# A change to a kernel

A Trainium2 kernel in raw Bass. Each change is traced through the code before it is run; then its result is given, and at the end why.

## The inputs

From the reference program:

~~~python
kernel_name = 'mk_gnn_preln_d2_gnn_r8_f81a59'
~~~

The reference program's inputs, by name, type and shape:

~~~text
x: float32 [6250, 256]
src: int32 [100000]
dst: int32 [100000]
edge_attr_256: float32 [100000, 256]
L0_gnn_u: float32 [64, 256]
L0_gnn_Wq: float32 [256, 256]
L0_gnn_bq: float32 [256]
L0_gnn_Wk: float32 [256, 256]
L0_gnn_bk: float32 [256]
L0_gnn_Wv: float32 [256, 256]
L0_gnn_bv: float32 [256]
L0_gnn_Wo: float32 [256, 256]
L0_gnn_bo: float32 [256]
L0_gnn_W1: float32 [256, 768]
L0_gnn_b1: float32 [256]
L0_gnn_W2: float32 [256, 256]
L0_gnn_b2: float32 [256]
L1_gnn_W1: float32 [256, 256]
L1_gnn_b1: float32 [256]
L1_gnn_Wn: float32 [512, 256]
L1_gnn_bn: float32 [256]
L1_gnn_w_param: float32 [256]
L1_gnn_b_param: float32 [256]
~~~

## The kernel

This version passes the check below. Parts that the changes do not touch are left out, as marked.

~~~python
import itertools
from contextlib import ExitStack
import concourse.bass as bass
from concourse import mybir
F32, F16 = mybir.dt.float32, mybir.dt.float16
I32, I16 = mybir.dt.int32, mybir.dt.int16
ALU = mybir.AluOpType
ACT = mybir.ActivationFunctionType
AX = mybir.AxisListType.X
P = 128
N, E, D = 6250, 100000, 256
HEADS = 8
DH = D // HEADS
KD = D // P
WIN = 256
NW = -(-N // WIN)
CH = KD * WIN
NBLK = 2 * NW
# ... lines 19 to 23 left out
SORTS = G1 + GROUPS
# ... lines 25 to 39 left out
OHS = 12
QUAD = 4
# ... lines 42 to 51 left out
TREE_ATOM = SLOT_ATOM + -(-NWS // SLOTW)
# ... lines 53 to 55 left out
TURN_ATOM = FINAL_ATOM + 5
BIAS_ATOM = FINAL_ATOM + 9
ATOMS = FINAL_ATOM + 13
LAG = 5
LAST_STEP = 146
# ... lines 61 to 66 stand in the diff
EB = 4
EBLK = EB * P
EBLKS = -(-SPREAD * EG // EBLK)
ELAST = (SPREAD * EG - (EBLKS - 1) * EBLK) // EB
EARLY = 16
ETILES = EB * EBLKS
COPIES = 4
AROWS = NBLK * P
# ... lines 75 to 81 left out
XLOADS = 16 * CBODIES
# ... lines 83 to 88 left out
TAIL = N - (NBLK - 2) * P
VECS = ["bq", "bk", "bv", "bo", "b1", "lb1", "wp", "bp"]
class Chain:
    def __init__(self, eng, sem, base=0):
        self.eng, self.sem, self.base, self.n = eng, sem, base, 0
    def mark(self, ins):
        self.n += 1
        ins.then_inc(self.sem, 1)
    def sync(self):
        self.eng.wait_ge(self.sem, self.base + self.n)
    def do(self, ins):
        self.mark(ins)
        self.sync()
def gnn_program(nc, a, out):
    ctx = ExitStack()
    with ctx:
        def sb(name, shape, dt=F32):
            return ctx.enter_context(nc.sbuf_tensor(name, shape, dt))
        def sem(name):
            return ctx.enter_context(nc.semaphore(name))
        y0_dram = nc.dram_tensor("y0_scratch", (NW, P, CH), F32).ap()
# ... lines 110 to 115 stand in the diff
        store = sb("store", [P, (NW + 2 * CHB) * CH])
        oh = sb("oh", [P, CHB * CH])
        dist = sb("dist", [P, 2 * CH])
        msk = sb("msk", [P, NWS * COLS], F16)
        cum = sb("cum", [P, NWS * COLS], F16)
# ... lines 121 to 139 left out
        w1bT = sb("w1bT", [P, KD * D])
        w2T = sb("w2T", [P, KD * D])
        lw1 = sb("lw1", [P, KD, D])
        wn = sb("wn", [P, 2 * KD, D])
        b2bc = sb("b2bc", [P, D])
        bnbc = sb("bnbc", [P, D])
        ident = sb("ident", [P, P])
        tri = sb("tri", [P, P])
        ones = sb("ones", [P, P])
# ... lines 149 to 163 left out
        rwexp = sb("rwexp", [P, KD])
# ... lines 165 to 169 left out
        y9 = sb("y9", [P, KD, HEADS + 1])
        m9 = sb("m9", [HEADS + 1, D])
        st = sb("st", [P, NBLK, 6])
        mean = sb("mean", [P, NBLK])
        var = sb("var", [P, NBLK])
# ... lines 175 to 183 stand in the diff
        def slot2k(t, n):
            return t[:, n * CH:(n + 1) * CH]
        pre, ring = store[:, 0:NW * CH], store[:, NW * CH:]
        ohv = oh[:, 0:OHS * SW].rearrange("p (k n) -> p k n", n=SW)
        distv = dist[:, :].rearrange("p (k n) -> p k n", n=SW)
        ohr = oh[:, OHS * SW:].bitcast(F16).rearrange("p (b v n) -> p b v n", b=2, v=2)
        spare = store[:, RING * D:].bitcast(F16)
        tmov = spare[:, 0:2 * BATCH * TILES].rearrange("p (b n) -> p b n", b=2)
        after = RING * D + BATCH * TILES
# ... lines 193 to 217 left out
        at = [0]
        def area(size):
            at[0] += size
            return agg[:, at[0] - size:at[0]]
# ... lines 222 to 231 left out
        w1aT, w1cT, woT = slot2k(oh, 0), slot2k(oh, 1), slot2k(oh, 2)
        w9 = slot2k(dist, 0).rearrange("p (k n) -> p k n", k=2)
# ... lines 234 to 237 left out
        def vec(name, k):
            c = 2 * VECS.index(name) + k
            return vcol[:, c:c + 1]
# ... lines 241 to 252 left out
        s_ps, s_hs, s_fi = sem("s_prestore"), sem("s_htstore"), sem("s_foldin")
# ... lines 254 to 266 left out
        s_xl = [sem(f"s_xl{q}") for q in range(CHB)]
        s_xb, s_p1, s_t1, s_r, s_p2, s_x1, s_bn = (sem(n) for n in
                                                  ("s_xb", "s_p1", "s_t1", "s_r", "s_p2", "s_x1", "s_bn"))
        s_yl = [sem(f"s_yl{q}") for q in range(CHB)]
        s_ys = [sem(f"s_ys{q}") for q in range(CHB)]
        s_gs = [sem(f"s_gs{q}") for q in range(CHB)]
        s_h2, s_y0, s_t2, s_h2T, s_p3, s_ht, s_sg, s_t3, s_gc = (sem(n) for n in
# ... lines 274 to 285 stand in the diff
                return 0.75
            if a < COUNT_ATOM:
                return 0.8
            if SLOT_ATOM <= a < TREE_ATOM:
# ... lines 290 to 305 left out
        STAGES = (range(0, G1), range(G1, SORTS))
        def steps(stage):
            for g in STAGES[stage]:
                for t in range(TILES):
                    yield g, t
            for t in range(TAILS):
                yield STAGES[stage][-1] + 1, t
        def jobs_at(stage, g, t):
            jobs = []
            if t < TAILS and g - 1 in STAGES[stage]:
                jobs.append((g - 1, TILES + t))
            if g in STAGES[stage]:
                jobs.append((g, t))
            return jobs
        ORDER = [job for stage in range(2) for g, t in steps(stage) for job in jobs_at(stage, g, t)]
        NTH = {job: n for n, job in enumerate(ORDER)}
        JOBS1 = G1 * JT
        def atoms_at(stage, g, t):
# ... lines 324 to 329 stand in the diff
            return 16 * sum(TB if b % BEATS < BEATS - 1 else TILES - TB * (BEATS - 1) for b in range(beat % SLOTS, beat + 1, SLOTS))
        def load_starts(p):
            return p == TILES or p % LOADS == 0
        def load_of(g, p):
            stop = next(n for n in range(p + 1, JT + 1) if n in (TILES, JT) or n % LOADS == 0)
            return slice(g % 2 * JW + p, g % 2 * JW + stop)
        def table(g, n, width):
            at = g % 2 * width + n
            return slice(at, at + 1)
# ... lines 339 to 351 left out
        K = slice(0, KP)
        @block.sync
        def _(sp):
            whole = (EBLKS - 1) * EBLK
            sp.dma_start(raw_src[0:EBLKS - 1, :], a["src"][0:whole].rearrange("(r f) -> r f", r=EBLKS - 1)).then_inc(s_src, 16)
            sp.dma_start(raw_src[EBLKS - 1:EBLKS, 0:ELAST * EB], a["src"][whole:SPREAD * EG].unsqueeze(0)).then_inc(s_src, 16)
# ... lines 358 to 364 left out
            for n, key in enumerate(("src", "dst")):
# ... lines 366 to 369 left out
            for n, name in enumerate(VECS):
                sp.dma_start(vrow[2 * n:2 * n + 2, :], a[name].rearrange("(k p) -> k p", k=2)).then_inc(s_vec, 16)
            def x_rows(n):
                at, sem_of = slot2k(ring, n % CHB).rearrange("p (j f) -> p j f", j=2), s_xl[n % CHB]
                if n == NW - 1:
                    sp.dma_start(at[0:TAIL, 0, :], a["x"][N - TAIL:N, :]).then_inc(sem_of, 16)
                else:
                    sp.dma_start(at, a["x"][n * WIN:(n + 1) * WIN, :].rearrange("(j p) f -> p j f", p=P)).then_inc(sem_of, 16)
# ... lines 378 to 384 left out
            sp.dma_start(wn[:, :, :], a["wn"].rearrange("(k p) f -> p k f", p=P)).then_inc(s_w3, 16)
            sp.dma_start(b2bc[:, :], a["b2"].partition_broadcast(P)).then_inc(s_w3, 16)
            sp.dma_start(bnbc[:, :], a["bn"].partition_broadcast(P)).then_inc(s_w3, 16)
# ... lines 388 to 412 left out
            for r in range(COPIES):
                for n in range(sum(FILLS[:r]), sum(FILLS[:r + 1])):
                    sp.dma_start(agg[:, n * CH:(n + 1) * CH].rearrange("p (j f) -> p j f", j=2),
# ... lines 416 to 427 left out
            def y0_store(n):
                sp.wait_ge(s_y0, n + 1)
                sp.dma_start(y0_dram[n], agg[:, n * CH:(n + 1) * CH]).then_inc(s_ys[n % CHB], 16)
            def ht_store(n):
                sp.wait_ge(s_ht, n + 1)
                sp.dma_start(ht_dram[n], pre[:, n * CH:(n + 1) * CH]).then_inc(s_hs, 16)
            def g_store(n):
                sp.wait_ge(s_gc, n + 1)
                sp.dma_start(g_chunks[n], slot2k(ring, CHB + n % CHB).rearrange("p (j f) -> p j f", j=2)).then_inc(s_gs[n % CHB], 16)
            for n in range(NW + 3):
                if n < NW:
                    y0_store(n)
                if 1 <= n <= NW:
# ... lines 441 to 448 stand in the diff
                else:
                    sp.wait_ge(s_fy2, n - LASTS + 1)
                at = pre[:, n * CH:(n + 1) * CH].rearrange("p (j f) -> p j f", j=2)
                if n == NW - 1:
                    sp.dma_start(out[N - TAIL:N, :], at[0:TAIL, 0, :]).then_inc(s_fs, 16)
                else:
                    sp.dma_start(out[n * WIN:(n + 1) * WIN, :].rearrange("(j p) f -> p j f", p=P), at).then_inc(s_fs, 16)
# ... lines 456 to 462 stand in the diff
            for n in range(NW - 2 * CHB - 4, NW):
                result(n)
            sp.wait_ge(s_fs, 16 * NW)
        @block.gpsimd
        def _(gp):
            gp.memset(zeros, 0.0).then_inc(s_zt, 1)
            gp.iota(rows0[0:KP, :], pattern=[[0, G1], [1, COLS]], base=0, channel_multiplier=COLS).then_inc(s_gi, 1)
            gp.iota(dec_a[:, :], pattern=[[1, 2 * P]], base=0, channel_multiplier=0).then_inc(s_gi, 1)
            gp.iota(dec_b[:, 0:2], pattern=[[P, 2]], base=0, channel_multiplier=1).then_inc(s_gi, 1)
            gp.memset(ones[:, :], 1.0).then_inc(s_gi, 1)
            gp.memset(zr[:, :], 0.0).then_inc(s_gi, 1)
            gp.wait_ge(s_gi, 5)
            gp.affine_select(out=tri[:, :], in_=ones[:, :], compare_op=ALU.is_gt, fill=0.0, base=0,
                             pattern=[[1, P]], channel_multiplier=-1).then_inc(s_gi, 1)
            gp.affine_select(out=ident[:, :], in_=ones[:, :], compare_op=ALU.is_equal, fill=0.0, base=0,
                             pattern=[[1, P]], channel_multiplier=-1).then_inc(s_gi, 1)
            for t in range(ETILES):
                b, j, r = t // EB, t % EB, copy_of(t)
                if j == 0:
                    gp.wait_ge(s_ix, b + 1)
                if j % 2 == 0:
                    gp.wait_ge(s_mg, t // 2 + 1)
                if nth_on_copy(t) == 0:
                    gp.wait_ge(s_zf[r], 16)
                else:
                    gp.wait_ge(s_sa[r], 16 * nth_on_copy(t))
                gp.indirect_dma_start(out=aggc_dram[r][:, :], out_offset=bass.IndirectOffsetOnAxis(ap=idx1[:, b, j:j + 1], axis=0),
                                      in_=merged[:, t // 2 % MSLOTS, (t % 2) * D:(t % 2 + 1) * D], in_offset=None,
                                      compute_op=ALU.add).then_inc(s_sa[r], 16)
            for r in range(COPIES):
                gp.wait_ge(s_sa[r], 16 * sum(copy_of(t) == r for t in range(ETILES)))
            gp.sem_inc(s_z, 1)
            gp.wait_ge(s_a1, 2 + NW)
            gp.wait_ge(s_ps, 16 * NW)
            def fold_piece(to, by, n):
                into, off = (aggc_dram[r].rearrange("(p c) f -> p (c f)", p=P)[:, n * PIECE:(n + 1) * PIECE] for r in (to, by))
                gp.dma_start(into, off, accum_op=ALU.add).then_inc(s_fa, 16)
            def gathers(table_dram, g):
                gp.wait_ge(s_dec, g + 1)
                stage = 0 if g < G1 else 1
                for t in range(TILES):
                    at, done = g * TILES + t, 0
                    old_g, old_t = divmod(at - RING, TILES)
                    if at >= RING and old_g in STAGES[stage]:
                        done = NTH[old_g, old_t + TAILS] + 1
                    old = beat_of(g, t) - SLOTS
                    if t % TB == 0 and old // BEATS in STAGES[stage]:
                        done = max(done, NTH[old // BEATS, old % BEATS * TB] + 1)
                    if done:
                        gp.wait_ge(s_mm, done)
                    gp.indirect_dma_start(out=store[:, at % RING * D:(at % RING + 1) * D], out_offset=None, in_=table_dram,
# ... lines 514 to 516 left out
                    if t % 8 == 7 and g < 2 and n < PIECES:
                        if g and n == 0:
                            gp.wait_ge(s_fa, 16 * PIECES)
# ... lines 520 to 522 left out
            def clear(n):
                gp.wait_ge(s_ys[n % CHB], 16 * (n // CHB) + 16)
                gp.memset(agg[:, n * CH:(n + 1) * CH], 0.0).then_inc(s_z2, 1)
            for n in range(NW):
                gp.wait_ge(s_h2, n + 1)
                at = agg[:, n * CH:(n + 1) * CH]
                gp.tensor_tensor(at, at, slot2k(ring, n % CHB), ALU.add).then_inc(s_y0, 1)
# ... lines 530 to 533 left out
            for q in range(CHB):
                gp.wait_ge(s_gs[q], 16 * CBODIES)
            gp.wait_ge(s_hs, 16 * NW)
            for g in range(G1, SORTS):
                gathers(g_dram[:, :], g)
# ... lines 539 to 549 stand in the diff
        @block.scalar
        def _(act):
            act.wait_ge(s_zt, 1)
            for r in range(2):
                act.dma_start(aggc_dram[r].rearrange("(p c e) f -> p c (e f)", p=P, c=5),
                              zeros.unsqueeze(1).to_broadcast([P, 5, 10 * D])).then_inc(s_zf[r], 16)
# ... lines 556 to 562 left out
            for r in range(2, COPIES):
                act.dma_start(aggc_dram[r].rearrange("(p c e) f -> p c (e f)", p=P, c=5),
                              zeros.unsqueeze(1).to_broadcast([P, 5, 10 * D])).then_inc(s_zf[r], 16)
            def weights_ready():
                for n, (dst, src) in enumerate(((w1aT, pt[0]), (w1bT, pt[2]), (w1cT, pt[3]), (w2T, pS), (woT, pt[0]))):
                    act.wait_ge(s_wt, n + 1)
                    act.copy(dst[:, 0:CH] if n in (0, 2, 4) else dst[:, :], src[:, :]).then_inc(s_wtc, 1)
                act.wait_ge(s_vc, 1)
                act.activation(wexp[:, :], vcol[:, 2 * VECS.index("wp"):2 * VECS.index("wp") + 2], ACT.Exp).then_inc(s_we, 1)
            def norm_relu(n):
                act.wait_ge(s_xl[n % CHB], XLOADS + 16 * (n // CHB) + 16)
                xq = slot2k(ring, n % CHB)
                for j in range(2):
                    k = n * 2 + j
                    r = act.activation(xq[:, j * D:(j + 1) * D], xq[:, j * D:(j + 1) * D], ACT.Relu,
                                       bias=nmr[:, k:k + 1], scale=rstd[:, k:k + 1])
                r.then_inc(s_h, 1)
            def h_out(n):
                act.wait_ge(s_tp, n + CHB + 1)
                act.copy(slot2k(ring, CHB + n % 2), pt[0][:, :]).then_inc(s_hT, 1)
            def weights_out(n):
                act.wait_ge(s_wtr, n + 1)
                act.copy(w9[0:HEADS, n % 2, :], pt[0][0:HEADS, 0:WIN]).then_inc(s_w9, 1)
            def pre_out(n):
# ... lines 587 to 590 left out
                for m in range(KD):
                    r = act.activation(pre[:, n * CH + m * WIN:n * CH + (m + 1) * WIN], pt[2 + n % 2][:, m * WIN:(m + 1) * WIN],
                                       ACT.Identity, bias=vec("b1", m))
                r.then_inc(s_pv, 1)
            def merged_out(h):
# ... lines 596 to 599 left out
                act.copy(merged[:, h % MSLOTS, :], (pA, pB)[h % 2][:, :]).then_inc(s_mg, 1)
            for b in range(EBLKS):
# ... lines 602 to 604 left out
                if b == FIRST - 1:
                    act.wait_ge(s_var, 1)
                    act.activation(rstd[:, :], var[:, :], ACT.Sqrt).then_inc(s_sq, 1)
# ... lines 608 to 626 left out
            def distances(q):
                for n in range(QUAD * q, min(QUAD * q + QUAD, len(ORDER))):
                    g, p = ORDER[n]
                    if p == 0:
                        act.wait_ge(s_nl, 2 * g + 2)
                    if n >= 2 * QUAD:
                        act.wait_ge(s_oh, n - 2 * QUAD + 1)
                    r = act.activation(distv[:, n % (2 * QUAD), :], iota1[:, :], ACT.Abs, bias=nloc_all[:, table(g, p, JT)])
                r.then_inc(s_abs, 1)
            def onehots(q):
                act.wait_ge(s_abs, q + 1)
                for n in range(QUAD * q, min(QUAD * q + QUAD, len(ORDER))):
# ... lines 639 to 649 stand in the diff
            folded = aggc_dram[1].rearrange("(c j p) f -> c p j f", p=P, j=2)
            def fold_load(n):
                if n >= FSLOTS:
                    act.wait_ge(s_fi, n - FSLOTS + 1)
                act.dma_start(fold[n % FSLOTS].rearrange("p (j f) -> p j f", j=2), folded[n]).then_inc(s_fc[n % FSLOTS], 16)
            def fold_out(n):
                act.wait_ge(s_ft, n + 1)
                act.copy(agg[:, n * CH:(n + 1) * CH], (pA, pB)[n % 2][:, :]).then_inc(s_fe, 1)
# ... lines 658 to 661 left out
            for n in range(NW + 2):
# ... lines 663 to 670 left out
                act.activation(slot2k(ring, CHB + n % CHB), pre[:, n * CH:(n + 1) * CH], ACT.Relu).then_inc(s_r, 1)
            act.wait_ge(s_var, 2)
            act.activation(rstd[:, :], var[:, :], ACT.Sqrt).then_inc(s_sq, 1)
            act.wait_ge(s_ln, 2)
            def norm_relu2(n):
# ... lines 676 to 678 left out
                for k in range(2 * n, 2 * n + 2):
                    r = act.activation(slot2k(ring, n % CHB)[:, k % 2 * D:(k % 2 + 1) * D], agg[:, k * D:(k + 1) * D],
                                       ACT.Relu, bias=nmr[:, k:k + 1], scale=rstd[:, k:k + 1])
                r.then_inc(s_h2, 1)
            act.activation(warm, wexp[0:1, 0:1], ACT.Sigmoid)
            for n in range(3):
                norm_relu2(n)
            for n in range(NW):
# ... lines 687 to 691 left out
                for m in range(KD):
                    r = act.activation(slot2k(dist, n % 2)[:, m * WIN:(m + 1) * WIN], pre[:, n * CH + m * WIN:n * CH + (m + 1) * WIN],
                                       ACT.Sigmoid, bias=vec("bp", m), scale=wexp[:, m:m + 1])
                r.then_inc(s_sg, 1)
            act.wait_ge(s_t3, NW)
            stage_onehots(JOBS1 // QUAD, -(-len(ORDER) // QUAD))
            def logs(n):
                act.wait_ge(s_v4, n + 1)
                t, u = slot2k(ring, n % CHB), slot2k(oh, n % CHB)
                act.activation(u, t, ACT.Ln, bias=1.0, scale=-1.0).then_inc(s_cl, 1)
# ... lines 702 to 714 stand in the diff
                at = slice(i * 2 * CHB, (i + 1) * 2 * CHB)
                act.activation(var[:, at], var[:, at], ACT.Sqrt).then_inc(s_nq, 1)
            for n in range(NW):
                logs(n)
# ... lines 719 to 725 left out
            act.wait_ge(s_nr, CBODIES)
            for n in range(LASTS, NW):
                for j in range(2):
                    at = agg[:, n * CH + j * D:n * CH + (j + 1) * D]
                    r = act.activation(at, at, ACT.Relu, scale=rstd[:, 2 * n + j:2 * n + j + 1])
                r.then_inc(s_o2, 1)
        @block.vector
        def _(dve):
            def ts(o, i, a1, a2, o0, o1=None):
                return dve.tensor_scalar(o, i, a1, a2, o0, o1) if o1 is not None else dve.tensor_scalar(o, i, a1, a2, o0)
            pc = Chain(dve, s_p)
            pc.mark(dve.memset(maskh[:, :, :], 0.0))
            pc.mark(dve.memset(slot2k(dist, 0), 1.0))
            pc.sync()
            for k in range(KD):
                for r in range(P // DH):
                    pc.mark(dve.memset(maskh[r * DH:(r + 1) * DH, k, k * (P // DH) + r:k * (P // DH) + r + 1], 1.0))
            dve.wait_ge(s_gi, CONSTS)
            pc.mark(dve.tensor_copy(iota1[:, :], dec_a[:, 0:SW]))
            pc.mark(dve.tensor_copy(iota2[:, :, :], dec_a[:, 0:JT].unsqueeze(2).to_broadcast([P, JT, 2])))
            pc.mark(dve.tensor_copy(iotac[:, :], dec_b[:, 0:2]))
            pc.mark(ts(low[:, :], tri[:, :], -1.0, 1.0, ALU.mult, ALU.add))
            pc.mark(dve.tensor_copy(ident16[:, :], ident[:, :]))
            pc.mark(ts(trash[:, :], dec_b[:, 0:1], float(N), None, ALU.add))
            pc.do(dve.memset(src_rows, float(N + P)))
            dve.wait_ge(s_src, 32)
            held = ELAST * EB
            pc.mark(dve.tensor_copy(src_rows[0:EBLKS, 0:held], raw_src[0:EBLKS, 0:held]))
            pc.mark(dve.tensor_copy(src_rows[0:EBLKS - 1, held:], raw_src[0:EBLKS - 1, held:]))
# ... lines 755 to 757 left out
            pc.do(dve.tensor_copy(scol[:, :, :], pS[:, 0:ETILES].rearrange("p (j b) -> p j b", j=EB)))
            pc.mark(ts(dcol[:, :, :], scol[:, :, :], trash[:, :], None, ALU.subtract))
            pc.do(ts(key16[:, :, :], scol[:, :, :], float(KEY0), None, ALU.add))
            pc.do(dve.tensor_copy(skey[:, :, :], key16.bitcast(F16)[:, :, :]))
            dve.sem_inc(s_scol, 1)
            dve.wait_ge(s_keys, 32)
            pc.do(ts(part_a[K, :], sort_keys[K, :], 7, None, ALU.logical_shift_right))
            pc.do(dve.tensor_copy(win[K, :], part_a[K, :]))
            pc.do(ts(v2i[K, :], sort_keys[K, :], float(KEY0), None, ALU.add))
            half = G1 * COLS
            pc.mark(ts(v1i[K, 0:half], rows0[K, :], float(KEY0), None, ALU.add))
            pc.do(ts(v1i[K, half:], keys[K, 0:GROUPS * COLS], float(KEY0), None, ALU.add))
            def weights_ready():
# ... lines 771 to 774 left out
                for n, (w, bias, dst) in enumerate(((wk_raw, "bk", k8), (wv_raw, "bv", v8))):
                    for k in range(KD):
                        pc.mark(dve.tensor_tensor(dot[:, k, :], w[:, k, :], u_bc, ALU.mult))
                    pc.sync()
                    pc.do(dve.tensor_reduce(kv[:, n, :], dot, AX, ALU.add))
                    c = 2 * VECS.index(bias)
                    pc.do(dve.tensor_tensor(kv[:, n, :], kv[:, n, :], vcol[:, c:c + 2], ALU.add))
                    for k in range(KD):
                        pc.mark(ts(dst[:, k, :], maskh[:, k, :], kv[:, n, k:k + 1], None, ALU.mult))
# ... lines 784 to 798 left out
                dve.tensor_copy(m9[:, :], pt[2][0:HEADS + 1, 0:D]).then_inc(s_mc, 1)
# ... lines 800 to 822 left out
            def rank_atom(sig, chain, n):
                do = chain.mark
# ... lines 825 to 857 left out
                elif n == PLACE_ATOM + 8:
                    ts(w2c[:, :], w2c[:, :], float(SW), float(SW), ALU.mult, ALU.subtract).then_inc(s_w2, 1)
# ... lines 860 to 863 left out
                elif n < SPLIT_ATOM:
                    to, count, by = ((0, 12, 24), (12, 12, 24), (0, 12, 12), (0, 6, 6), (0, 3, 3), (0, 1, 48), (1, 1, 1), (0, 1, 1))[n - TREE_ATOM]
# ... lines 866 to 903 left out
            def final_atom(sig, n):
                w128 = pR[:, 128:128 + JT]
                if n == 0:
                    dve.wait_ge(s_offr, sig + 1)
                    dve.scalar_tensor_tensor(out=jobtile, in0=w128, scalar=-1.0 / SW, in1=dec_a[:, 0:JT],
                                             op0=ALU.mult, op1=ALU.add).then_inc(s_lag, 1)
                    ts(off_all[:, sig % 2 * JW:sig % 2 * JW + JT], pR[0:1, 128:128 + JT], float(D // SW), None, ALU.mult)
                elif n == 1:
# ... lines 912 to 915 left out
                    ts(lagr[:, :], jobtile[0:1, :], float(sig * TILES), None, ALU.add).then_inc(s_lag, 1)
                elif n == 2:
                    dve.wait_ge(s_lag, 4 * sig + 2)
                    ts(lagr[:, :], lagr[:, :], RING - 1, None, ALU.bitwise_and).then_inc(s_lag, 1)
                elif n == 3:
# ... lines 921 to 924 left out
                    ts(slot_all[:, sig % 2 * JW:sig % 2 * JW + JT], lagr[:, :], 8, None, ALU.logical_shift_left).then_inc(s_lag, 1)
                elif n == 4:
                    dve.wait_ge(s_code, 2 * sig + 1)
                    base = (SPREAD + sig) * EG if sig < G1 else 0
                    ts(idx_all[:, sig % 2 * TILES:(sig % 2 + 1) * TILES], codei[:, :], float(base - KEY0), float(base),
                       ALU.add, ALU.max).then_inc(s_dec, 1)
                    dve.wait_ge(s_code, 2 * sig + 2)
                    ts(nodes, node16i, float(KEY0), None, ALU.subtract).then_inc(s_node, 1)
# ... lines 933 to 949 left out
            def add_job(g, p):
# ... lines 951 to 961 left out
                to = agg[:, bass.ds(off, D)]
                if n:
                    dve.wait_ge(s_acc, n)
                dve.tensor_tensor(to, pt[n % TB][:, 0:D], to, ALU.add).wait_op(s_mm, n + 1, "sem-ge").then_inc(s_acc, 1)
# ... lines 966 to 987 left out
            def first_rows(b):
                dve.wait_ge(s_same, b + 1)
                dve.scalar_tensor_tensor(out=firsts[:, :, b], in0=seen[:, :, b], scalar=1.5, in1=dcol[:, :, b],
                                         op0=ALU.is_lt, op1=ALU.mult).then_inc(s_first, 1)
            def targets(b):
                dve.wait_ge(s_first, b + 1)
                ts(idx1[:, b, :], firsts[:, :, b], trash[:, :], None, ALU.add).then_inc(s_ix, 1)
            def stats(n):
                dve.wait_ge(s_xl[n % CHB], 16 * (n // CHB) + 16)
# ... lines 997 to 999 left out
            def scores(n):
                dve.wait_ge(s_sc, n + 1)
                sc, d = soft[:, 2, n % 2, :].rearrange("p (j h) -> p j h", j=2), soft[:, 0, n % 2, :]
                dve.scalar_tensor_tensor(out=sc, in0=pt[0][:, 0:2 * HEADS].rearrange("p (j h) -> p j h", j=2),
                                         scalar=float(DH) ** -0.5, in1=sbias[:, :, :], op0=ALU.mult, op1=ALU.add).then_inc(s_scv, 1)
                dve.wait_ge(s_scv, n + 2)
                dve.tensor_tensor(d, soft[:, 2, n % 2, :], soft[:, 2, n % 2, :], ALU.subtract).then_inc(s_d, 1)
            def weights(n):
                dve.wait_ge(s_e, n + 1)
                dve.reciprocal(soft[:, 2, n % 2, :], soft[:, 1, n % 2, :]).then_inc(s_po, 1)
                dve.wait_ge(s_po, n + 1)
                dve.tensor_tensor(soft[:, 1, n % 2, :], soft[:, 1, n % 2, :], soft[:, 2, n % 2, :], ALU.mult).then_inc(s_wg, 1)
# ... lines 1012 to 1040 left out
            def fold_in(n):
                dve.wait_ge(s_fc[n % FSLOTS], loads_before(n % FSLOTS) + 16 * (n // FSLOTS + 1))
                at = agg[:, n * CH:(n + 1) * CH]
                dve.tensor_tensor(at, fold[n % FSLOTS], at, ALU.add).then_inc(s_fi, 1)
            def add_sums(n):
# ... lines 1046 to 1048 left out
                dve.tensor_tensor(pc_, pt[n % 2][:, :], pc_, ALU.add).then_inc(s_t1, 1)
# ... lines 1050 to 1053 left out
            for n in range(NW):
# ... lines 1055 to 1059 left out
                xq = slot2k(ring, q)
                x2 = xq.rearrange("p (j f) -> p j f", j=2)
                dve.wait_ge(s_xl[q], 2 * XLOADS + 16 * (n // CHB) + 16)
                dve.tensor_tensor(x2, x2, b2bc[:, :].unsqueeze(1).to_broadcast([P, 2, D]), ALU.add).then_inc(s_xb, 1)
                dve.wait_ge(s_xb, n + 1)
                dve.wait_ge(s_p2, n + 1)
                dve.tensor_tensor(agg[:, n * CH:(n + 1) * CH], pt[2 + n % 2][:, :], xq, ALU.add).then_inc(s_x1, 1)
                dve.wait_ge(s_x1, n + 1)
                for k in range(2 * n, 2 * n + 2):
                    r = dve.bn_stats(st[:, k, :], agg[:, k * D:(k + 1) * D])
# ... lines 1070 to 1072 left out
            def h2_out(n):
                dve.wait_ge(s_t2, n + 1)
                dve.tensor_copy(slot2k(oh, n % CHB), pt[n % 2][:, :]).then_inc(s_h2T, 1)
            def ht_out(n):
                dve.wait_ge(s_p3, n + 1)
                for m in range(KD):
                    r = ts(pre[:, n * CH + m * WIN:n * CH + (m + 1) * WIN], pt[2 + n % 2][:, m * WIN:(m + 1) * WIN], vec("lb1", m), 0.0,
                           ALU.add, ALU.max)
                r.then_inc(s_ht, 1)
            def g_out(n):
# ... lines 1083 to 1085 left out
                dve.tensor_copy(slot2k(ring, CHB + n % CHB), (pA, pB)[n % 2][:, :]).then_inc(s_gc, 1)
# ... lines 1087 to 1089 left out
                ht_out(n)
                if n + 2 < NW:
                    h2_out(n + 2)
                if n:
                    g_out(n - 1)
# ... lines 1095 to 1100 stand in the diff
                dve.wait_ge(s_bm, n + 1)
                dve.wait_ge(s_ft, NW + n + 1)
                ts(slot2k(ring, q), sums_at[q][:, :], 1e-6, 0.9999999, ALU.max, ALU.min).then_inc(s_v4, 1)
# ... lines 1104 to 1142 stand in the diff
                if n + 2 < NW:
                    ratio(n + 2)
# ... lines 1145 to 1157 stand in the diff
            for n in range(LASTS, NW):
                dve.wait_ge(s_o2, n - LASTS + 1)
                at = pre[:, n * CH:(n + 1) * CH]
                dve.tensor_tensor(at, at, agg[:, n * CH:(n + 1) * CH], ALU.add).then_inc(s_fy2, 1)
        @block.tensor
        def _(pe):
            for s, n in ((s_tp, CHB), (s_scv, 1), (s_a1, 2),
                         (s_pv, 2), (s_bm, CHB), (s_bd, 2)):
                pe.sem_inc(s, n)
            def mm(o, l, r, start, stop, skip=False):
                return pe.matmul(o, l, r, start=start, stop=stop, skip_group_check=skip)
# ... lines 1169 to 1174 left out
            def weights_ready():
# ... lines 1176 to 1179 left out
                for n, (w, c0, p) in enumerate(((w1_raw, 0, pt[0]), (w1_raw, 2, pt[2]), (w1_raw, 4, pt[3]), (w2_raw, 0, pS),
                                                (wo_raw, 0, pt[0]))):
# ... lines 1182 to 1189 left out
                for b in range(KD):
                    for k in range(KD):
                        mm(pR[:, 384 + b * HEADS:384 + (b + 1) * HEADS], wq_raw[:, k, b * P:(b + 1) * P], k8[:, k, :], k == 0, k == 1)
                for k in range(KD):
                    r = mm(pR[:, 416:416 + HEADS], vec("bq", k).to_broadcast([P, P]), k8[:, k, :], k == 0, k == 1)
# ... lines 1195 to 1197 left out
                for b in range(KD):
                    for k in range(KD):
                        r = mm(pR[:, 448 + b * HEADS:448 + (b + 1) * HEADS], wT(woT, k, b), v8[:, k, :], k == 0, k == 1)
                r.then_inc(s_y, 1)
                pe.wait_ge(s_yc, 1)
                for b in range(KD):
                    r = mm(pt[2][0:HEADS + 1, 0:D], y9[:, b, :], wTk(w1cT, b), b == 0, b == 1)
                r.then_inc(s_m, 1)
            def rank_sums(sig):
                pe.wait_ge(s_cnt, sig + 1)
                mm(pR[0:KP, 0:NWS], tri[0:KP, 0:KP], cnt[0:KP, :], True, True)
                mm(pR[:, 64:64 + NWS], ones[0:KP, :], cnt[0:KP, :], True, True).then_inc(s_pre, 1)
# ... lines 1210 to 1212 left out
            def job_windows(alone):
                for j in range(2):
                    width = min(P, JT - j * P)
                    r = mm(pR[:, 128 + j * P:128 + j * P + width], w2c[:, j:j + 1].to_broadcast([P, P]), ident[:, 0:width],
# ... lines 1217 to 1222 left out
            def job_biases(sig):
                pe.wait_ge(s_pick, sig + 1)
                pe.wait_ge(s_node, 2 * sig + 2)
                mm(pR[:, 128:128 + JT], turned[:, 0, :], pick[:, 0, :], True, False, True)
                mm(pR[:, 128:128 + JT], turned[0:TREST, 1, :], pick[0:TREST, 1, :], False, False, True)
# ... lines 1228 to 1232 left out
            def close_slots():
                mm(pS[:, 0:BOTH], zr[:, 0:P], zr[:, :], False, True, True).then_inc(s_scat, 1)
# ... lines 1235 to 1267 left out
            def sum_rows(b):
                pe.wait_ge(s_el[b % ESLOTS], 16 * (b // ESLOTS + 1))
                pe.wait_ge(s_same, b + 1)
                for j in range(EB):
# ... lines 1272 to 1274 left out
                    r = mm((pA, pB)[h % 2][:, (j % 2) * D:(j % 2 + 1) * D], same[0:rows_of(b), b % QSLOTS, j, :],
# ... lines 1276 to 1278 left out
            def h_transpose(n):
                hq = slot2k(ring, n % CHB)
                pe.wait_ge(s_h, n + 1)
                pe.wait_ge(s_scv, n + 1)
                for j in range(2):
                    for k in range(KD):
                        r = pe.transpose(pt[0][:, k * WIN + j * P:k * WIN + (j + 1) * P], hq[:, j * D + k * P:j * D + (k + 1) * P],
                                         ident[:, :])
                r.then_inc(s_tp, 1)
            def weight_transpose(n):
# ... lines 1289 to 1292 left out
                for j in range(2):
                    r = pe.transpose(pt[0][0:HEADS, j * P:(j + 1) * P], soft[:, 1, n % 2, j * HEADS:(j + 1) * HEADS], ident[:, :])
                r.then_inc(s_wtr, 1)
            def h_product(n):
                hT = slot2k(ring, CHB + n % 2)
# ... lines 1298 to 1300 left out
                for m in range(KD):
                    for k in range(KD):
                        mm(pt[2 + n % 2][:, m * WIN:(m + 1) * WIN], wT(w1aT, k, m), hT[:, k * WIN:(k + 1) * WIN],
                           k == 0 and m == 0, False, True)
            def weighted(n):
                pe.wait_ge(s_w9, n + 1)
                for m in range(KD):
                    r = mm(pt[2 + n % 2][:, m * WIN:(m + 1) * WIN], m9[:, m * P:(m + 1) * P], w9[0:HEADS + 1, n % 2, :], False, m == 1, True)
                r.then_inc(s_a1, 1)
            def score_product(n):
                hT = slot2k(ring, CHB + n % 2)
                if n:
                    pe.wait_ge(s_w9, n)
                for j in range(2):
                    for k in range(KD):
                        r = mm(pt[0][:, j * HEADS:(j + 1) * HEADS], hT[:, k * WIN + j * P:k * WIN + (j + 1) * P], qk[:, k, :], k == 0, k == 1)
# ... lines 1317 to 1319 left out
            for b in range(EBLKS):
# ... lines 1321 to 1341 left out
                    weighted(n - 1)
                elif n is None and chunk_of(b - CSTEP) == NW - 1:
                    weighted(NW - 1)
                if n is not None:
# ... lines 1346 to 1351 stand in the diff
                if load_starts(p):
                    _, values = nc.values_load_multi_w_load_instructions(
                        slot_all[0:1, load_of(g, p)], [mybir.EngineType.PE], min_val=0, max_val=(RING - 1) * D,
                        skip_runtime_bounds_check_because="a number below 64 times 256")
                    slots.update(((g, p + i), v) for i, v in enumerate(values))
# ... lines 1357 to 1359 left out
                mm(pt[n % TB][:, 0:D], ohv[:, n % OHS, :], store[:, bass.ds(slot, D)], True, True
                   ).wait_op(s_oh, n + 1, "sem-ge").then_inc(s_mm, 1)
            def tiles(stage):
                for g, t in steps(stage):
                    for g_, p in jobs_at(stage, g, t):
                        if p == 0:
                            pe.wait_ge(s_off, g + 1)
                        if p < TILES and p % TB == 0:
# ... lines 1368 to 1373 stand in the diff
            tiles(0)
            def fold_transpose(n):
                pe.wait_ge(s_fi, n + 1)
                if n >= 2:
                    pe.wait_ge(s_fe, n - 1)
                for j in range(2):
                    for k in range(KD):
                        r = pe.transpose((pA, pB)[n % 2][:, k * WIN + j * P:k * WIN + (j + 1) * P],
                                         agg[:, n * CH + j * D + k * P:n * CH + j * D + (k + 1) * P], ident[:, :])
                r.then_inc(s_ft, 1)
            def sums_product(n):
# ... lines 1385 to 1387 left out
                for m in range(KD):
                    for k in range(KD):
                        r = mm(pt[n % 2][:, m * WIN:(m + 1) * WIN], wT(w1bT, k, m),
                               agg[:, n * CH + k * WIN:n * CH + (k + 1) * WIN], k == 0, k == 1)
# ... lines 1392 to 1396 left out
            for n in range(NW):
# ... lines 1398 to 1402 left out
                rT = slot2k(ring, CHB + n % CHB)
                if n >= 2:
                    pe.wait_ge(s_x1, n - 1)
                for j in range(2):
                    for k in range(KD):
                        r = mm(pt[2 + n % 2][:, j * D:(j + 1) * D], rT[:, k * WIN + j * P:k * WIN + (j + 1) * P], wTk(w2T, k), k == 0, k == 1)
                r.then_inc(s_p2, 1)
            pe.wait_ge(s_w3, 64)
            def h2_transpose(n):
                hq = slot2k(ring, n % CHB)
# ... lines 1413 to 1415 left out
                for j in range(2):
                    for k in range(KD):
                        r = pe.transpose(pt[n % 2][:, k * WIN + j * P:k * WIN + (j + 1) * P], hq[:, j * D + k * P:j * D + (k + 1) * P],
                                         ident[:, :])
                r.then_inc(s_t2, 1)
            def ht_product(n):
# ... lines 1422 to 1424 left out
                for m in range(KD):
                    for k in range(KD):
                        r = mm(pt[2 + n % 2][:, m * WIN:(m + 1) * WIN], lw1[:, k, m * P:(m + 1) * P],
                               slot2k(oh, n % CHB)[:, k * WIN:(k + 1) * WIN], k == 0, k == 1)
                r.then_inc(s_p3, 1)
            def g_transpose(n):
# ... lines 1431 to 1433 left out
                p, s = (pA, pB)[n % 2], slot2k(dist, n % 2)
                for j in range(2):
                    for k in range(KD):
                        r = pe.transpose(p[:, j * D + k * P:j * D + (k + 1) * P], s[:, k * WIN + j * P:k * WIN + (j + 1) * P], ident[:, :])
# ... lines 1438 to 1440 left out
            for n in range(NW):
                ht_product(n)
# ... lines 1443 to 1449 left out
            pe.wait_ge(s_acc, len(ORDER))
            def sums_transpose(n):
                if n >= CHB:
                    pe.wait_ge(s_v4, n - CHB + 1)
                for j in range(2):
                    for k in range(KD):
                        r = pe.transpose(sums_at[n % CHB][:, k * WIN + j * P:k * WIN + (j + 1) * P],
                                         agg[:, n * CH + j * D + k * P:n * CH + j * D + (k + 1) * P], ident[:, :])
# ... lines 1458 to 1472 stand in the diff
                if n + CHB - 2 < NW:
                    sums_transpose(n + CHB - 2)
                bundle_product(n)
_IN = {"x": "x", "src": "src", "dst": "dst", "edge_attr": "edge_attr_256", "u": "L0_gnn_u", "wq": "L0_gnn_Wq",
       "bq": "L0_gnn_bq", "wk": "L0_gnn_Wk", "bk": "L0_gnn_bk", "wv": "L0_gnn_Wv", "bv": "L0_gnn_bv",
       "wo": "L0_gnn_Wo", "bo": "L0_gnn_bo", "w1": "L0_gnn_W1", "b1": "L0_gnn_b1", "w2": "L0_gnn_W2",
       "b2": "L0_gnn_b2", "lw1": "L1_gnn_W1", "lb1": "L1_gnn_b1", "wn": "L1_gnn_Wn", "bn": "L1_gnn_bn",
       "wp": "L1_gnn_w_param", "bp": "L1_gnn_b_param"}
def kernel(**inputs):
# ... lines 1482 to 1486 left out
    for short, name in _IN.items():
        v = np.ascontiguousarray(inputs[name])
        arrays[f"in_{short}"] = v
        args[short] = nc.dram_tensor(f"in_{short}", v.shape, mybir.dt.from_np(v.dtype), kind="ExternalInput").ap()
    out = nc.dram_tensor("out_0", (N, D), F32, kind="ExternalOutput").ap()
    gnn_program(nc, args, out)
    return run(nc, [arrays], core_ids=[0]).results[0]["out_0"]
~~~

## The check

Each version is built for the chip and then run in the instruction-level simulator with its race detector on. The run must end, and the outputs must be finite and agree with the reference within bounds. A version can fail by a data race, a semaphore race, a deadlock, NaN or inf, wrong values, a read of memory that it has not written, or a refusal by the build. The simulator fills memory that was never written with NaN and refuses most reads of bytes that still belong to an earlier tile. The race detector takes semaphore waits and drains, with what follows from them, as order. Queue order serves between TensorE's matmuls and transposes, except in the row-tile case below; on another engine it does not order a compute instruction's write after an earlier compute instruction's read, whatever the distance. It also counts as data races, when nothing orders them, two engines on one PSUM bank and 32-partition quadrant, reads included; two matmuls from different row tiles of one tiling mode into one bank and quadrant; and two Pool instructions in which different Q7 cores both read or both write the same 16 partitions, the cores being counted from each operand's start partition. A wait on an engine's compute instruction covers its earlier compute instructions. Most reads of SBUF or PSUM bytes last written under another tensor's name are refused, padding included.

## Change 1, to the kernel above

~~~diff
--- before.py
+++ after.py
@@ -61,6 +61,9 @@
 CHB = 5
 CBODIES = NW // CHB
 LASTS = NW - CHB
+OUT_LAG = 9
+BSCALE = 2.0 ** -8
+BMAX = 2.0 ** 65
 EPS = 1e-5
 FMAX = 3.4028234663852886e38
 EB = 4
@@ -110,6 +113,7 @@
         aggc_dram = [nc.dram_tensor(f"agg_copy{r}", (AROWS, D), F32).ap() for r in range(COPIES)]
         pre_dram = nc.dram_tensor("pre_scratch", (NW, P, CH), F32).ap()
         ht_dram = nc.dram_tensor("ht_scratch", (NW, P, CH), F32).ap()
+        q_dram = nc.dram_tensor("ht_product", (NW, P, CH), F32).ap()
         g_dram = nc.dram_tensor("g_table", (NBLK * P, D), F32).ap()
         g_chunks = g_dram.rearrange("(c j p) f -> c p j f", p=P, j=2)
         agg = sb("agg", [P, NW * CH])
@@ -175,9 +179,8 @@
         rstd = sb("rstd", [P, NBLK])
         nmr = sb("nmr", [P, NBLK])
         ss = sb("ss", [P, NBLK])
-        tops = sb("tops", [P, NBLK])
-        rtop = sb("rtop", [P, NBLK])
-        warm = rtop[0:1, 0:1]
+        within = sb("within", [P, NBLK])
+        warm = within[0:1, 0:1]
         bank = [ctx.enter_context(nc.psum_tensor(f"bank{i}", [P, 512], F32)) for i in range(8)]
         pt, pS, pR, pA, pB = bank[0:4], bank[4], bank[5], bank[6], bank[7]
         sums_at = (pA, pB, pS, pR, bank[2])
@@ -274,12 +277,14 @@
             ("s_h2", "s_y0", "s_t2", "s_h2T", "s_p3", "s_ht", "s_sg", "s_t3", "s_gc"))
         s_cl, s_lnd, s_c, s_bm, s_bd, s_sqd = (sem(n) for n in
             ("s_cl", "s_lnd", "s_c", "s_bm", "s_bd", "s_sqd"))
-        s_nv, s_nq, s_nr, s_dif = sem("s_nv"), sem("s_nq"), sem("s_nr"), sem("s_dif")
+        s_nv, s_nq, s_nr = sem("s_nv"), sem("s_nq"), sem("s_nr")
         s_fl = [sem(f"s_y0load{i}") for i in range(CBODIES)]
         s_fs = sem("s_resultstore")
         s_o, s_fy, s_bn0, s_v4 = (sem(n) for n in ("s_o", "s_fy", "s_bn0", "s_v4"))
         s_o2, s_fy2 = sem("s_relu2"), sem("s_result2")
-        s_top, s_tr = sem("s_top"), sem("s_rowscale")
+        s_bs = sem("s_bundlesum")
+        s_hl, s_qp, s_qo, s_qs = sem("s_htload"), sem("s_htproduct"), sem("s_htproductout"), sem("s_htproductstore")
+        s_wnr = sem("s_wnrows")
         CONSTS = 7
         def job_weight(a):
             if a < SCAN_ATOM:
@@ -324,6 +329,13 @@
             if g not in STAGES[stage] or g + 1 >= SORTS:
                 return range(0)
             return (PLAIN if g == STAGES[stage][0] else HEADED)[t]
+        HT_STEPS = [(g, t) for g in STAGES[1][:-1] for t in (50, 54, 58, 147, 151, 155)]
+        HT_STEPS += [(STAGES[1][-1], 4 + 6 * i) for i in range(2 * NW - len(HT_STEPS))]
+        HT_HALF = {at: divmod(i, 2) for i, at in enumerate(HT_STEPS)}
+        HT_QUAD = {}
+        for (g, t), (n, j) in HT_HALF.items():
+            if j:
+                HT_QUAD[min((NTH[jobs_at(1, g, t)[-1]] + OHS + 2) // QUAD + 1, -(-len(ORDER) // QUAD) - 1)] = n
         def beat_of(g, t):
             return g * BEATS + t // TB
         def rows_landed(beat):
@@ -441,8 +453,16 @@
                     ht_store(n - 1)
                 if n >= 3:
                     g_store(n - 3)
+            sp.wait_ge(s_hs, 16 * NW)
+            sp.dma_start(w1bT[:, :], ht_dram[0]).then_inc(s_hl, 16)
+            for n in range(NW):
+                if n + 1 < NW:
+                    sp.wait_ge(s_qp, n + 1)
+                    sp.dma_start(w1bT[:, :], ht_dram[n + 1]).then_inc(s_hl, 16)
+                sp.wait_ge(s_qo, n + 1)
+                sp.dma_start(q_dram[n], w2T[:, :]).then_inc(s_qs, 16)
             sp.wait_ge(s_mm, len(ORDER))
-            sp.wait_ge(s_hs, 16 * NW)
+            sp.wait_ge(s_qs, 16 * NW)
             def result(n):
                 if n < LASTS:
                     sp.wait_ge(s_fy, n + 1)
@@ -456,7 +476,9 @@
             for n in range(NW):
                 q = n % CHB
                 sp.wait_ge(s_bm, n + 1)
-                sp.dma_start(slot2k(ring, CHB + q), ht_dram[n]).then_inc(s_xl[q], 16)
+                if n >= CHB:
+                    sp.wait_ge(s_bd, n - CHB + 3)
+                sp.dma_start(slot2k(ring, CHB + q), q_dram[n]).then_inc(s_xl[q], 16)
                 sp.dma_start(pre[:, n * CH:(n + 1) * CH], y0_dram[n]).then_inc(s_fl[n // CHB], 16)
                 if n >= 2 * CHB + 4:
                     result(n - 2 * CHB - 4)
@@ -539,11 +561,6 @@
             for n in range(LASTS):
                 if n % CHB == 0:
                     gp.wait_ge(s_fl[n // CHB], 16 * CHB)
-                    gp.wait_ge(s_nr, n // CHB + 1)
-                for j in range(2):
-                    at = agg[:, n * CH + j * D:n * CH + (j + 1) * D]
-                    r = gp.tensor_scalar(at, at, rstd[:, 2 * n + j:2 * n + j + 1], 0.0, ALU.mult, ALU.max)
-                r.then_inc(s_o, 1)
                 gp.wait_ge(s_o, n + 1)
                 at = pre[:, n * CH:(n + 1) * CH]
                 gp.tensor_tensor(at, at, agg[:, n * CH:(n + 1) * CH], ALU.add).then_inc(s_fy, 1)
@@ -639,11 +656,18 @@
                     if n >= OHS:
                         act.wait_ge(s_mm, n - OHS + 1)
                     act.activation(ohv[:, n % OHS, :], distv[:, n % (2 * QUAD), :], ACT.Relu, bias=1.0, scale=-1.0).then_inc(s_oh, 1)
+            def upper_out(n):
+                act.wait_ge(s_qp, n + 1)
+                if n:
+                    act.wait_ge(s_qs, 16 * n)
+                act.copy(w2T[:, :], (pA, pB)[n % 2][:, :]).then_inc(s_qo, 1)
             def stage_onehots(first, last):
                 distances(first)
                 for q in range(first, last):
                     if q + 1 < last:
                         distances(q + 1)
+                    if q in HT_QUAD:
+                        upper_out(HT_QUAD[q])
                     onehots(q)
             act.wait_ge(s_a1, 2 + NW)
             stage_onehots(0, JOBS1 // QUAD)
@@ -702,13 +726,13 @@
                 act.wait_ge(s_cl, n + 1)
                 act.activation(t, t, ACT.Ln).then_inc(s_lnd, 1)
             def squares(n):
-                act.wait_ge(s_tr, n + 1)
+                act.wait_ge(s_bd, n + 3)
                 if n >= 2:
                     act.wait_ge(s_sqd, n - 1)
                 for j in range(2):
                     k = n * 2 + j
                     r = act.activation(slot2k(dist, n % 2)[:, j * D:(j + 1) * D], agg[:, k * D:(k + 1) * D], ACT.Square,
-                                       scale=rtop[:, k:k + 1], accum_out=ss[:, k:k + 1])
+                                       scale=BSCALE, accum_out=ss[:, k:k + 1])
                 r.then_inc(s_sqd, 1)
             def norms(i):
                 act.wait_ge(s_nv, i + 1)
@@ -1095,6 +1119,9 @@
             g_out(NW - 1)
             dve.wait_ge(s_z2, NW)
             tiles(1)
+            for k in range(KD):
+                r = ts(wn[:, KD + k, :], wn[:, KD + k, :], rwexp[:, k:k + 1], None, ALU.mult)
+            r.then_inc(s_wnr, 1)
             dve.wait_ge(s_acc, len(ORDER))
             def ratio(n):
                 q = n % CHB
@@ -1104,39 +1131,33 @@
             def unsigmoid(n):
                 q = n % CHB
                 dve.wait_ge(s_lnd, n + 1)
-                dve.tensor_tensor(slot2k(ring, q), slot2k(ring, q), slot2k(oh, q), ALU.subtract).then_inc(s_dif, 1)
-                dve.wait_ge(s_dif, n + 1)
                 for m in range(KD):
-                    h = slot2k(ring, q)[:, m * WIN:(m + 1) * WIN]
-                    r = ts(h, h, vec("bp", m), rwexp[:, m:m + 1], ALU.subtract, ALU.mult)
+                    h, u = (t[:, m * WIN:(m + 1) * WIN] for t in (slot2k(ring, q), slot2k(oh, q)))
+                    r = dve.scalar_tensor_tensor(out=h, in0=h, scalar=vec("bp", m), in1=u, op0=ALU.subtract, op1=ALU.subtract)
                 r.then_inc(s_c, 1)
             def bundle(n):
                 dve.wait_ge(s_bm, n + CHB + 1)
-                bc = bnbc[:, :].unsqueeze(1).to_broadcast([P, 2, D])
-                dve.tensor_tensor(agg[:, n * CH:(n + 1) * CH].rearrange("p (j f) -> p j f", j=2),
-                                  pt[n % CHB % 2][:, :].rearrange("p (j f) -> p j f", j=2), bc, ALU.add).then_inc(s_bd, 1)
-            def scale(n):
-                at = slice(2 * n, 2 * n + 2)
-                dve.wait_ge(s_bd, n + 3)
-                dve.tensor_reduce(tops[:, at], agg[:, n * CH:(n + 1) * CH].rearrange("p (j f) -> p j f", j=2), AX, ALU.max,
-                                  apply_absolute_value=True).then_inc(s_top, 1)
-                dve.wait_ge(s_top, 2 * n + 1)
-                ts(rtop[:, at], tops[:, at], 1e-30, None, ALU.max).then_inc(s_top, 1)
-                dve.wait_ge(s_top, 2 * n + 2)
-                dve.reciprocal(rtop[:, at], rtop[:, at]).then_inc(s_tr, 1)
+                dve.wait_ge(s_xl[n % CHB], 3 * XLOADS + 16 * (n // CHB) + 16)
+                dve.tensor_tensor(agg[:, n * CH:(n + 1) * CH], pt[n % CHB % 2][:, :], slot2k(ring, CHB + n % CHB),
+                                  ALU.add).then_inc(s_bs, 1)
+                dve.wait_ge(s_bs, n + 1)
+                ts(agg[:, n * CH:(n + 1) * CH], agg[:, n * CH:(n + 1) * CH], BMAX, -BMAX, ALU.min, ALU.max).then_inc(s_bd, 1)
             def norm_in(i):
                 dve.wait_ge(s_sqd, CHB * (i + 1))
                 at = slice(i * 2 * CHB, (i + 1) * 2 * CHB)
-                ts(var[:, at], ss[:, at], 2.0 ** -100, None, ALU.max).then_inc(s_nv, 1)
+                pc.mark(ts(within[:, at], ss[:, at], FMAX * BSCALE ** 2, None, ALU.is_le))
+                ts(var[:, at], ss[:, at], (1e-12 * BSCALE) ** 2, None, ALU.max).then_inc(s_nv, 1)
             def norm_out(i):
                 dve.wait_ge(s_nq, i + 1)
                 at = slice(i * 2 * CHB, (i + 1) * 2 * CHB)
-                pc.do(ts(mean[:, at], tops[:, at], 1e30, None, ALU.min))
-                pc.do(dve.tensor_tensor(var[:, at], var[:, at], mean[:, at], ALU.mult))
-                pc.mark(ts(nmr[:, at], var[:, at], FMAX ** 0.5, None, ALU.is_le))
-                pc.do(ts(var[:, at], var[:, at], 1e-12, None, ALU.max))
                 pc.do(dve.reciprocal(var[:, at], var[:, at]))
-                dve.tensor_tensor(rstd[:, at], var[:, at], nmr[:, at], ALU.mult).then_inc(s_nr, 1)
+                dve.scalar_tensor_tensor(out=rstd[:, at], in0=var[:, at], scalar=BSCALE, in1=within[:, at], op0=ALU.mult, op1=ALU.mult).then_inc(s_nr, 1)
+            def positive(n):
+                dve.wait_ge(s_nr, n // CHB + 1)
+                for k in (2 * n, 2 * n + 1):
+                    at = agg[:, k * D:(k + 1) * D]
+                    r = ts(at, at, rstd[:, k:k + 1], 0.0, ALU.mult, ALU.max)
+                r.then_inc(s_o, 1)
             ratio(0)
             ratio(1)
             for n in range(NW):
@@ -1145,13 +1166,15 @@
                 unsigmoid(n)
                 if n:
                     bundle(n - 1)
-                    scale(n - 1)
                 if n > CHB and n % CHB == 1:
                     norm_in(n // CHB - 1)
                 elif n > CHB and n % CHB == 3:
                     norm_out(n // CHB - 1)
+                if n >= OUT_LAG:
+                    positive(n - OUT_LAG)
             bundle(NW - 1)
-            scale(NW - 1)
+            for n in range(NW - OUT_LAG, LASTS):
+                positive(n)
             norm_in(CBODIES - 1)
             norm_out(CBODIES - 1)
             dve.wait_ge(s_fl[CBODIES - 1], 16 * CHB)
@@ -1346,6 +1369,16 @@
                     score_product(n)
                 for k in atoms[half:]:
                     sort_atom(0, k)
+            def upper_product(n, j):
+                pe.wait_ge(s_hl, 16 * (n + 1))
+                if n >= 2:
+                    pe.wait_ge(s_qo, n - 1)
+                to = (pA, pB)[n % 2][:, j * D:(j + 1) * D]
+                for k in range(KD):
+                    mm(to, w1bT[:, k * WIN + j * P:k * WIN + (j + 1) * P], wn[:, k, :], k == 0, False)
+                r = mm(to, ones[0:1, :], bnbc[0:1, :], False, True)
+                if j:
+                    r.then_inc(s_qp, 1)
             slots = {}
             def sum_job(g, p):
                 n = NTH[g, p]
@@ -1368,6 +1401,8 @@
                             beat = beat_of(g, p)
                             pe.wait_ge(s_g[beat % SLOTS], rows_landed(beat))
                         sum_job(g_, p)
+                    if g in STAGES[stage] and (g, t) in HT_HALF:
+                        upper_product(*HT_HALF[g, t])
                     for a in atoms_at(stage, g, t):
                         sort_atom(g + 1, a)
             pe.wait_ge(s_pv, 2 + NW)
@@ -1458,15 +1493,14 @@
                 r.then_inc(s_ft, 1)
             def bundle_product(n):
                 q, b = n % CHB, n % CHB % 2
-                pe.wait_ge(s_xl[q], 3 * XLOADS + 16 * (n // CHB) + 16)
                 pe.wait_ge(s_c, n + 1)
                 pe.wait_ge(s_bd, n + 1 + (q == 0))
                 for j in range(2):
-                    for k in range(2 * KD):
-                        src = slot2k(ring, CHB + q) if k < KD else slot2k(ring, q)
-                        at = (k % KD) * WIN + j * P
-                        r = mm(pt[b][:, j * D:(j + 1) * D], src[:, at:at + P], wn[:, k, :], k == 0, k == 2 * KD - 1)
+                    for k in range(KD):
+                        at = k * WIN + j * P
+                        r = mm(pt[b][:, j * D:(j + 1) * D], slot2k(ring, q)[:, at:at + P], wn[:, KD + k, :], k == 0, k == KD - 1)
                 r.then_inc(s_bm, 1)
+            pe.wait_ge(s_wnr, 1)
             for n in range(CHB - 2):
                 sums_transpose(n)
             for n in range(NW):
~~~

### Trace

1. The hunks in order.
- Constants OUT_LAG=9, BSCALE=2^-8, BMAX=2^65.
- DRAM scratch q_dram.
- tops and rtop go, `within` comes; `warm` now aliases within.
- s_dif, s_top, s_tr go; s_bs, s_hl, s_qp, s_qo, s_qs, s_wnr come.
- HT_STEPS, HT_HALF, HT_QUAD schedule tables.
- SP streams ht_dram through w1bT and stores w2T into q_dram; it later loads q_dram, not ht_dram, into ring slots CHB+q, with a new s_bd wait.
- Pool loses its scaling and its s_nr wait.
- ScalarE: upper_out copies pA/pB to w2T; squares use BSCALE.
- VectorE: scales wn rows KD.., fused unsigmoid, new bundle, norm_in, norm_out, positive.
- TensorE: upper_product into pA/pB; bundle_product halves; s_wnr wait.

2. Sizes: NW=25, CHB=5, CBODIES=5, LASTS=20, KD=2, XLOADS=80. SBUF shrinks by one [P, 50] tensor. Three more semaphores net; the full list is partly left out, so no total.

3. Algebra. ht sits as feature on partitions, node on columns, so `w1bT[:, k*WIN+j*P:...]` times `wn[:, k, :]` gives nodes by D at columns j*D. The third matmul adds ones[0:1] times bnbc[0:1], shapes [1,128] and [1,256], the bias. Bundle adds pt, also j*D columns. Layouts agree. Scaling wn's lower rows by rwexp equals scaling each feature of h. (t-bp)-u equals the old (t-u)-bp.

4. Norms. ss = sum(x²)·2^-16. The limit FMAX·2^-16 is 2^112; a clamped element alone gives 2^114, so within=0, while 256 such sum to 2^122, finite. The floor is about 1.5e-29, a normal number. rstd = BSCALE/sqrt(ss) = 1/norm. A clamped value times 0 stays finite.

5. PSUM for upper_product. Could pA still be in use by g_out(24)? TensorE reaches (G1, 50) only after sum jobs that waited on gathers, and Pool issued those after `gp.wait_ge(s_gs[q], 16 * CBODIES)`; the g stores follow s_gc. Ordered. Product n waits s_qo n-1, so upper_out(n-2) has left the same bank. The group opens with k=0, closes with the bias matmul, and j=1 opens only later in the same bank: `first_mm` clears bits, not data, as the Trainium skill's PSUM page says, so half 0 keeps its closed sum. The K=1 bias matmul shares a bank with K=128 ones: a different tile size, not two row tiles of one mode, and TensorE completes matmuls in order.

6. End of the stage: sums_transpose(0) writes pA, last read by upper_out(24). TensorE waits s_acc for all jobs; that needs the last one-hot, and `upper_out` stands before `onehots(q)` at a quad no later than the last. A wait on that one-hot covers the copy.

7. SBUF reuse. w1bT: load 0 follows s_hs 400, hence every ht product, which TensorE issues after its last w1bT reads in sums_product. Load n+1 waits s_qp n+1, raised on the j=1 half only, so both halves have read. w2T: upper_out(0) waits s_qp 1, after all s_p2 matmuls; upper_out(n) waits s_qs 16n, the previous store. SP stores after s_qo n+1. `s_hl` and `s_qs` each have one transfer in flight, and waits ask for full multiples.

8. Is there a cycle among TensorE, ScalarE and SP? Let J be the job index at product n's second half. The copy sits at quad (J+14)//4+1, so at least J+15 jobs are one-hotted before it; TensorE reaches J without it. To get there ScalarE needs s_mm up to about J+6. Product n+2 (and load n+2, which waits for s_qo n+1) must come after that. Positions: 54 then 151; 147 then 50 of the next group, or 4 of the last; 155 then 58, or 16 of the last; in the last group second halves are 12 steps apart. All exceed six jobs. Second halves 147 and 155 are eight jobs apart, so no two share a quad.

9. Do all 50 steps exist? TILES and GROUPS are left out, so their exact values are not visible. With GROUPS=5 the list has 24 entries plus 26, last t=154; E/5=20000 gives 157 tiles, which holds 155. JT at most 256 fits this. The tails after t=154 are then many and the min() does not bite. Nothing printed contradicts it.

10. wn: VectorE rewrites rows KD.. in place after tiles(1). TensorE reads only rows 0..1 in upper_product and waits s_wnr before bundle_product. The DMA of wn is ordered through s_w3 64 on TensorE and then s_mm, on which VectorE waited.

11. Ring slot CHB+q. Load n≥5 waits s_bd n-2; s_bd starts at 2, so bundle(n-5) is complete, n-5+3. n=5 needs 3: bundle(0). n=24 needs 22: bundle(19). Bundle waits 240+16(n//5)+16 on s_xl, after three rounds of 80. q_dram is complete by `sp.wait_ge(s_qs, 16 * NW)`.

12. pt reuse: product n waits s_bd n+1, bundle(n-2); at q=0, n+2, bundle(n-1). VectorE runs bundle(n-1) at trip n after unsigmoid(n), needing only product n-1 and load n-1. Bundle's clamp waits s_bs n+1 on its own sum; one PSUM input only. squares wait s_bd n+3, the clamp.

13. norm_in(i) falls at trip 5i+6, needing squares up to 5i+4; bundle(5i+5) is done. norm_out(i) at 5i+8. positive(0) at trip 9, group 0 ready at 8; positive(5) at 14, group 1 ready at 13; positive(15) at 24, group 3 ready at 23; 16..19 afterwards. norm_in(4) follows. The lines placing ScalarE's norms calls are partly left out, but their s_nv/s_nq counts are unchanged.

14. within: written in norm_in with pc.mark, read after pc.do(reciprocal), whose sync covers it. The warm write by ScalarE precedes s_sqd, on which norm_in waited. positive writes agg after s_sqd, so after ScalarE's read; its rstd read waits s_nr.

15. Pool waits s_o n+1; both halves precede that increment. SP's result(n-14) needs positive(n-14), at trip n-5, which needs bundle(n-6) at most; load n-6 is long issued. s_fl groups complete by n-11. No cycle.

16. Forecast: no fault found on the printed lines. The riskiest new access is TensorE's write to pA/pB in stage 1 against ScalarE's copy and the later sums_transpose; `pe.wait_ge(s_qo, n - 1)` and the s_acc wait close it. The remaining doubt is the hidden group sizes and unprinted waits. A pass is expected.

Verdict before the run: it passes the check (chance of passing: 84 in 100).

### Result

The version was refused by the build.

~~~text
AssertionError: Valid range for Sqrt on the Scalar Engine is [0.0, 3.32306998946229e35], got 5.316912e36
~~~

## Trying a fix

The message gives ScalarE's Sqrt an upper limit of 3.32306998946229e35 and an input of 5.316912e36, which is 2^122. The change's `bundle` clamps entries to BMAX, 2^65; `squares` scales them by BSCALE to 2^57, squares them to 2^114, and `accum_out` over D = 256 of them gives 2^122. `norm_in` copies that into `var` with a floor only, and `norms` takes its Sqrt. `within` zeroes the row, but only afterwards, in `rstd`; finiteness does not satisfy Sqrt. A repair can bound `var` above and leave `ss` unchanged for the `within` test. The bound FMAX * BSCALE ** 2, 2^112 or about 5.19e33, is the test's own limit, so no accepted row changes. Lowering BMAX instead could let overflowing rows pass the test. The other printed Sqrt calls take layer-norm variances, which the change leaves alone.

~~~diff
--- before.py
+++ after.py
@@ -1147,5 +1147,5 @@
                 at = slice(i * 2 * CHB, (i + 1) * 2 * CHB)
                 pc.mark(ts(within[:, at], ss[:, at], FMAX * BSCALE ** 2, None, ALU.is_le))
-                ts(var[:, at], ss[:, at], (1e-12 * BSCALE) ** 2, None, ALU.max).then_inc(s_nv, 1)
+                ts(var[:, at], ss[:, at], (1e-12 * BSCALE) ** 2, FMAX * BSCALE ** 2, ALU.max, ALU.min).then_inc(s_nv, 1)
             def norm_out(i):
                 dve.wait_ge(s_nq, i + 1)
~~~

Every Sqrt input of `norms` now lies between about 1.5e-29 and 5.19e33, inside the range. Rows above the limit still fail `within`, read from `ss`, and get rstd 0; other rows keep their norm. The instruction count, operands and semaphores stay the same, so no new race or space use arises. What remains is a fault later in the run, in the output tail or the values, that this refusal hid. A pass is likely. Chance of passing: 84 in 100.

The patched version passed the check.

The run confirms that bounding `var` in `norm_in` clears the refusal and that the rest of the change passes the check; the patched version was not run on a chip. The patch cures the fault and gives up nothing. The tensor operands of the patched instruction stay the same, but it takes one more immediate and a second operation, so not all of its operands are unchanged. A smaller `BSCALE` would be another place to mend. That the other printed Sqrt calls take layer-norm variances is likely only, since the lines that fill `var` for them are left out.

## Why change 1 failed

The message states the rule that decides: a Sqrt operand must lie inside the range that it gives, and a finite fp32 value may lie outside it. Before the change, `scale=rtop[:, k:k + 1]` divided each row by its largest magnitude, so its sum of squares could not exceed about 256, and a floor in `norm_in` was enough.

The build refuses this version, so no program exists and nothing reaches a chip.

The trace in hindsight. Step 4 went wrong. It reached "256 such sum to 2^122, finite" and stopped there, taking a finite fp32 value for a legal operand. It never carried that sum into `act.activation(var[:, at], var[:, at], ACT.Sqrt)`.

The printed code showed two things before the run. `norm_in` bounds `var` from below only. The removed `rtop` scaling had kept the operand at about 256 or less, so without it the largest possible Sqrt input rose from about 2^8 to 2^122. That jump called for a question about the function's accepted range. At the upper end, step 4 asked only about overflow and about the zeroing by `within`, which is applied after the root. The limit itself was first shown by the message.

Step 14 looked at the order of `within` and not at what Sqrt receives. Step 16 named the PSUM reuse of pA and pB as the riskiest part, where steps 5 and 6 hold. It put the remaining doubt in hidden sizes and unprinted waits, while the lines that make the fault were printed.

Step 15 has one index too low: for result(n-14) with n-14 a multiple of CHB, the `s_fl` group ends at load n-10, not n-11. Its conclusion stands, because SP issues load n before `result(n - 2 * CHB - 4)`.

To carry over. When a change widens the values that can reach a function such as Sqrt, here by a fixed scale and a clamp in place of a per-row normalisation, carry the largest possible value to that function and compare it with the range the checker allows for it, not only with the fp32 maximum. A validity flag multiplied in after the Sqrt does not bound its input.
